# Two-layer mix, gated FFN, adapter and quantised projection as one hand-synchronised five-engine raw-Bass kernel

A Trainium2 kernel in raw Bass, reviewed for correctness before it was run.

## The reference

~~~python
import numpy as np
import jax
import jax.numpy as jnp
def _softmax(x, axis=-1):
    return jax.nn.softmax(x, axis=axis)
def _gelu(x):
    return jax.nn.gelu(x, approximate=True)
def _silu(x):
    return jax.nn.silu(x)
def _sigmoid(x):
    return jax.nn.sigmoid(x)
def _layernorm(x, axis=-1, eps=1e-05):
    m = jnp.mean(x, axis=axis, keepdims=True)
    v = jnp.var(x, axis=axis, keepdims=True)
    return (x - m) / jnp.sqrt(v + eps)
def _scatter_add(tgt, idx, src, axis=0):
    return tgt.at[idx].add(src)
def _segment_sum(src, seg, n):
    return jax.ops.segment_sum(src, seg, n)
kernel_name = 'mk_adaln_ffn_d2_seqx_r4_25f96d'
def setup_inputs(seed: int=0):
    np.random.seed(seed)
    _w = jnp.asarray
    def _rec_inputs():
        import jax
        import jax.numpy as jnp
        _rk = jax.random.key(seed)
        x = -7.109e-05 + 0.9999 * jax.random.normal(jax.random.fold_in(_rk, 1), (64, 64, 512), jnp.float32)
        _lenS = 64 - jax.random.randint(jax.random.fold_in(_rk, 7), (64,), 0, max(1, 64 // 4) + 1, jnp.int32)
        _lenS2 = 64 - jax.random.randint(jax.random.fold_in(_rk, 8), (64,), 0, max(1, 64 // 4) + 1, jnp.int32)
        itok_B_1_198 = jax.random.randint(jax.random.fold_in(_rk, 11), (64,), 1, 199, jnp.int32)
        itok_B_0_6 = jax.random.randint(jax.random.fold_in(_rk, 12), (64,), 0, 7, jnp.int32)
        return (x, itok_B_1_198, itok_B_0_6)
    x, itok_B_1_198, itok_B_0_6 = _rec_inputs()
    def _L0_cond_setup():
        import jax, jax.numpy as jnp
        import numpy as np
        B, C, T = (128, 64, 512)
        S, D = (200, 64)
        key = jax.random.key(seed)
        k1, k2, k3 = jax.random.split(key, 3)
        x = jax.random.normal(k1, (B, C, T), dtype=jnp.float32)
        conditions = jax.random.randint(k2, (B,), 0, S, dtype=jnp.int64)
        weights = jax.random.normal(k3, (S, C, D), dtype=jnp.float32) / jnp.sqrt(jnp.float32(C))
        return {'x': x, 'conditions': conditions, 'weights': weights}
    _L0_cond_all = _L0_cond_setup()
    _L0_cond_in = {k: v for k, v in _L0_cond_all.items() if k in ('weights',)}
    del _L0_cond_all
    def _L0_ffn_setup():
        import jax, jax.numpy as jnp
        import numpy as np
        HIDDEN = 512
        INTER = 1408
        B, S = (2, 512)
        def _ternary(key, shape):
            return jax.random.randint(key, shape, -1, 2).astype(jnp.float32)
        key = jax.random.key(seed)
        ks = jax.random.split(key, 7)
        x = jax.random.normal(ks[0], (B, S, HIDDEN), dtype=jnp.float32)
        gate_w = _ternary(ks[1], (INTER, HIDDEN))
        up_w = _ternary(ks[2], (INTER, HIDDEN))
        down_w = _ternary(ks[3], (HIDDEN, INTER))
        gate_s = jax.random.uniform(ks[4], (INTER,), minval=0.01, maxval=0.1, dtype=jnp.float32)
        up_s = jax.random.uniform(ks[5], (INTER,), minval=0.01, maxval=0.1, dtype=jnp.float32)
        down_s = jax.random.uniform(ks[6], (HIDDEN,), minval=0.01, maxval=0.1, dtype=jnp.float32)
        return {'x': x, 'gate_w': gate_w, 'up_w': up_w, 'down_w': down_w, 'gate_s': gate_s, 'up_s': up_s, 'down_s': down_s}
    _L0_ffn_all = _L0_ffn_setup()
    _L0_ffn_in = {k: v for k, v in _L0_ffn_all.items() if k in ('gate_w', 'up_w', 'down_w', 'gate_s', 'up_s', 'down_s')}
    del _L0_ffn_all
    def _L1_cond_setup():
        import jax, jax.numpy as jnp
        import numpy as np
        B, T, D_IN, D_OUT = (16, 512, 512, 512)
        N_ADAPTERS, RANK = (8, 16)
        key = jax.random.key(seed)
        k_x, k_w, k_a, k_b, k_s, k_idx = jax.random.split(key, 6)
        x = jax.random.normal(k_x, (B, T, D_IN), dtype=jnp.float32)
        W = jax.random.normal(k_w, (D_OUT, D_IN), dtype=jnp.float32) * (1.0 / np.sqrt(D_IN))
        A = jax.random.normal(k_a, (N_ADAPTERS, RANK, D_IN), dtype=jnp.float32) * 0.02
        Bm = jax.random.normal(k_b, (N_ADAPTERS, D_OUT, RANK), dtype=jnp.float32) * 0.02
        scalings = jnp.ones((N_ADAPTERS,), dtype=jnp.float32)
        adapter_idx = jax.random.randint(k_idx, (B,), 0, N_ADAPTERS, dtype=jnp.int32)
        return {'x': x, 'W': W, 'A': A, 'Bm': Bm, 'scalings': scalings, 'adapter_idx': adapter_idx}
    _L1_cond_all = _L1_cond_setup()
    _L1_cond_in = {k: v for k, v in _L1_cond_all.items() if k in ('W', 'A', 'Bm', 'scalings')}
    del _L1_cond_all
    def _L1_ffn_setup():
        import jax, jax.numpy as jnp
        import numpy as np
        EPS = 1e-05
        def _ternary_weight(w, eps=EPS):
            alpha = jnp.maximum(jnp.mean(jnp.abs(w)), eps)
            return jnp.clip(jnp.round(w / alpha), -1.0, 1.0) * alpha
        def _absmax_act(x, eps=EPS):
            scale = jnp.maximum(jnp.max(jnp.abs(x), axis=-1, keepdims=True), eps) / 127.0
            return jnp.clip(jnp.round(x / scale), -128.0, 127.0) * scale
        key = jax.random.key(seed)
        k1, k2, k3 = jax.random.split(key, 3)
        B, S, D_IN, D_OUT = (4, 2048, 512, 512)
        x = jax.random.normal(k1, (B, S, D_IN), dtype=jnp.float32)
        bound_w = 1.0 / np.sqrt(D_IN)
        weight = jax.random.uniform(k2, (D_OUT, D_IN), dtype=jnp.float32, minval=-bound_w, maxval=bound_w)
        bias = jax.random.uniform(k3, (D_OUT,), dtype=jnp.float32, minval=-bound_w, maxval=bound_w)
        return {'x': x, 'weight': weight, 'bias': bias}
    _L1_ffn_all = _L1_ffn_setup()
    _L1_ffn_in = {k: v for k, v in _L1_ffn_all.items() if k in ('weight', 'bias')}
    del _L1_ffn_all
    return {'x': x, 'itok_B_1_198': itok_B_1_198, 'itok_B_0_6': itok_B_0_6, 'L0_cond_weights': _L0_cond_in['weights'], 'L0_ffn_gate_w': _L0_ffn_in['gate_w'], 'L0_ffn_up_w': _L0_ffn_in['up_w'], 'L0_ffn_down_w': _L0_ffn_in['down_w'], 'L0_ffn_gate_s': _L0_ffn_in['gate_s'], 'L0_ffn_up_s': _L0_ffn_in['up_s'], 'L0_ffn_down_s': _L0_ffn_in['down_s'], 'L1_cond_W': _L1_cond_in['W'], 'L1_cond_A': _L1_cond_in['A'], 'L1_cond_Bm': _L1_cond_in['Bm'], 'L1_cond_scalings': _L1_cond_in['scalings'], 'L1_ffn_weight': _L1_ffn_in['weight'], 'L1_ffn_bias': _L1_ffn_in['bias']}
def reference(x, itok_B_1_198, itok_B_0_6, L0_cond_weights, L0_ffn_gate_w, L0_ffn_up_w, L0_ffn_down_w, L0_ffn_gate_s, L0_ffn_up_s, L0_ffn_down_s, L1_cond_W, L1_cond_A, L1_cond_Bm, L1_cond_scalings, L1_ffn_weight, L1_ffn_bias):
    import jax
    import jax.numpy as jnp
    def _L0_cond_ref(x, conditions, weights):
        import jax, jax.numpy as jnp
        import numpy as np
        B, C, T = (128, 64, 512)
        S, D = (200, 64)
        w = weights[conditions]
        return jnp.einsum('bct,bcd->bdt', x, w)
    def _L0_ffn_ref(x, gate_w, up_w, down_w, gate_s, up_s, down_s):
        import jax, jax.numpy as jnp
        import numpy as np
        HIDDEN = 512
        INTER = 1408
        B, S = (2, 512)
        def _ternary(key, shape):
            return jax.random.randint(key, shape, -1, 2).astype(jnp.float32)
        b, s, h = x.shape
        xf = x.reshape(b * s, h)
        g = jnp.einsum('th,ih->ti', xf, gate_w) * gate_s
        u = jnp.einsum('th,ih->ti', xf, up_w) * up_s
        hdn = jax.nn.silu(g) * u
        out = jnp.einsum('ti,hi->th', hdn, down_w) * down_s
        return out.reshape(b, s, -1)
    def _L1_cond_ref(x, W, A, Bm, scalings, adapter_idx):
        import jax, jax.numpy as jnp
        import numpy as np
        B, T, D_IN, D_OUT = (16, 512, 512, 512)
        N_ADAPTERS, RANK = (8, 16)
        H = jnp.einsum('btd,od->bto', x, W)
        A_b = A[adapter_idx]
        B_b = Bm[adapter_idx]
        s_b = scalings[adapter_idx]
        xa = jnp.einsum('btd,brd->btr', x, A_b)
        delta = jnp.einsum('btr,bor->bto', xa, B_b)
        delta = jax.lax.stop_gradient(delta * s_b[:, None, None])
        return H + delta
    def _L1_ffn_ref(x, weight, bias):
        import jax, jax.numpy as jnp
        import numpy as np
        EPS = 1e-05
        def _ternary_weight(w, eps=EPS):
            alpha = jnp.maximum(jnp.mean(jnp.abs(w)), eps)
            return jnp.clip(jnp.round(w / alpha), -1.0, 1.0) * alpha
        def _absmax_act(x, eps=EPS):
            scale = jnp.maximum(jnp.max(jnp.abs(x), axis=-1, keepdims=True), eps) / 127.0
            return jnp.clip(jnp.round(x / scale), -128.0, 127.0) * scale
        q_w = _ternary_weight(weight).astype(x.dtype)
        q_x = _absmax_act(x)
        return jnp.einsum('bsi,oi->bso', q_x, q_w) + bias.astype(x.dtype)
    x = x + _L0_ffn_ref(_L0_cond_ref(x, itok_B_1_198, L0_cond_weights), L0_ffn_gate_w, L0_ffn_up_w, L0_ffn_down_w, L0_ffn_gate_s, L0_ffn_up_s, L0_ffn_down_s)
    x = x + _L1_ffn_ref(_L1_cond_ref(x, L1_cond_W, L1_cond_A, L1_cond_Bm, L1_cond_scalings, itok_B_0_6), L1_ffn_weight, L1_ffn_bias)
    return x
_drawn_inputs = setup_inputs
def setup_inputs(seed=0):
    import zlib
    import numpy as np
    out = dict(_drawn_inputs(seed))
    spreads = {'L1_cond_scalings': (1.0, 0.6)}
    factors = {'L1_cond_A': 3.62, 'L1_cond_Bm': 3.624, 'L1_ffn_bias': 4.419}
    for name, (base, spread) in spreads.items():
        noise = np.random.default_rng([zlib.crc32(name.encode()), seed]).standard_normal(out[name].shape)
        drawn = base * np.exp(spread * noise) if base else spread * noise
        out[name] = jnp.asarray(drawn.astype(out[name].dtype))
    for name, factor in factors.items():
        out[name] = (out[name] * factor).astype(out[name].dtype)
    return out
~~~

## The kernel

A first version; none has passed the check yet.

The kernel keeps all weights but the mix weights resident in SBUF and walks 64 batches as eight chunks of 512 tokens, with features on partitions. Float32 products other than the mix become float32r high/low pairs; the first FFN's weights are tested at run time for clear low bits, and a plain float32 branch covers weights that are not exact. The second layer of chunk c-1 is interleaved into the first layer of chunk c, so the four working PSUM banks are shared between gate/up, adapter, projection and mix results. All ordering is by explicit semaphores, counted per chunk.

~~~python
from contextlib import ExitStack
import concourse.bass as bass
from concourse import mybir
ALU = mybir.AluOpType
ACT = mybir.ActivationFunctionType
AX = mybir.AxisListType
F32 = mybir.dt.float32
F32R = mybir.dt.float32r
BF16 = mybir.dt.bfloat16
I32 = mybir.dt.int32
RMAX = bass.bass_isa.ReduceOp.max
RADD = bass.bass_isa.ReduceOp.add
P = 128
LOW_BITS = 0xFFF
ROUND = 12582912.0
EPS = 1e-5
def adaln_ffn_kernel(nc, x_rows, x_cols, mix_idx, adapter_idx, mix_w, ffn0_w, gate_s, up_s, down_s,
                     w_t, a_t, b_t, scalings, qw_t, bias, out):
    BATCHES, C, D = x_rows.shape
    N_MIX = mix_w.shape[0]
    TILES = ffn0_w.shape[1]
    KD = D // P
    TOK = 512
    NB = TOK // C
    PAIRS = NB // 2
    CHUNKS = BATCHES // NB
    RANK = P // scalings.shape[0]
    H_AT, FFN_AT = 2, 7
    SCALE_AFTER, Q_AFTER = 3, (3, 4)
    with ExitStack() as ctx:
        def sb(name, shape, dt):
            return ctx.enter_context(nc.sbuf_tensor(name, shape, dt))
        def sem(name):
            return ctx.enter_context(nc.semaphore(name))
        w_bytes = TILES * 3 * D * 4
        w_at = (nc.sbuf_usable_end - w_bytes) // 64 * 64
        ffn0 = nc.alloc_sbuf_tensor_at("ffn0", [P, TILES, 3, D], F32, offset=w_at)
        ffn0_r = nc.alloc_sbuf_tensor_at("ffn0_r", [P, TILES, 3, D], F32R, offset=w_at)
        w_hi = sb("w_hi", [P, KD, D], F32R)
        w_lo = sb("w_lo", [P, KD, D], F32R)
        a_hi = sb("a_hi", [P, KD, P], F32R)
        a_lo = sb("a_lo", [P, KD, P], F32R)
        b_hi = sb("b_hi", [P, D], F32R)
        b_lo = sb("b_lo", [P, D], F32R)
        qw = sb("qw", [P, KD, D], BF16)
        stage = sb("stage", [P, KD, D], F32)
        a_stage = sb("a_stage", [P, KD, P], F32)
        b_stage = sb("b_stage", [P, D], F32)
        xr = sb("xr", [P, PAIRS, D], F32)
        mixw = sb("mixw", [P, PAIRS, P], F32)
        y_hi = sb("y_hi", [P, KD, TOK], F32R)
        y_lo = sb("y_lo", [P, KD, TOK], F32R)
        gated = sb("gated", [P, 2, TOK], F32)
        hid = sb("hid", [P, 2, TOK], F32)
        hid_hi = sb("hid_hi", [P, 2, TOK], F32R)
        hid_lo = sb("hid_lo", [P, 2, TOK], F32R)
        xc = sb("xc", [P, KD, TOK], F32)
        x1_hi = sb("x1_hi", [P, KD, TOK], F32R)
        x1_lo = sb("x1_lo", [P, KD, TOK], F32R)
        xa = sb("xa", [P, TOK], F32)
        xa_hi = sb("xa_hi", [P, TOK], F32R)
        xa_lo = sb("xa_lo", [P, TOK], F32R)
        h = sb("h", [P, KD, TOK], F32)
        amax = sb("amax", [P, TOK], F32)
        amax_all = sb("amax_all", [P, TOK], F32)
        scale = sb("scale", [P, TOK], F32)
        rscale = sb("rscale", [P, TOK], F32)
        q = sb("q", [P, KD, TOK], BF16)
        deq = sb("deq", [P, 2, TOK], F32)
        gs = sb("gs", [P, TILES], F32)
        us = sb("us", [P, TILES], F32)
        ds = sb("ds", [P, KD], F32)
        bs = sb("bs", [P, KD], F32)
        mix_i = sb("mix_i", [1, BATCHES], I32)
        ad_i = sb("ad_i", [P, BATCHES], I32)
        ad_f = sb("ad_f", [P, BATCHES], F32)
        scal = sb("scal", [P, P // RANK], F32)
        part_i = sb("part_i", [P, 2], I32)
        nums_i = sb("nums_i", [P, P // RANK], I32)
        own_i = sb("own_i", [P, 1], F32)
        nums = sb("nums", [P, P // RANK], F32)
        own = sb("own", [P, P // RANK], F32)
        own_s = sb("own_s", [P, 1], F32)
        mask = sb("mask", [P, BATCHES], F32)
        inexact = sb("inexact", [P, TILES], F32)
        inexact_to = sb("inexact_to", [P, TILES], F32)
        flags = sb("flags", [P, TILES], F32)
        low = h[:, 0:3, :].bitcast(I32)
        wsum = sb("wsum", [P, 4], F32)
        assert nc.sbuf_base <= w_at, (nc.sbuf_base, w_at)
        bank = [ctx.enter_context(nc.psum_tensor(f"bank{n}", [P, TOK], F32)) for n in range(4)]
        acc = [ctx.enter_context(nc.psum_tensor(f"acc{m}", [P, TOK], F32)) for m in range(KD)]
        small_in = sem("small_in")
        mix_idx_in = sem("mix_idx_in")
        ab_in = sem("ab_in")
        w_in = sem("w_in")
        qw_in = sem("qw_in")
        tile_in = [sem(f"tile_in{i}") for i in range(TILES)]
        xr_in = sem("xr_in")
        mixw_in = sem("mixw_in")
        xc_in = [sem(f"xc_in{m}") for m in range(KD)]
        stored = [sem(f"stored{m}") for m in range(KD)]
        mix_done = sem("mix_done")
        gate_done = sem("gate_done")
        up_done = sem("up_done")
        down_tile = sem("down_tile")
        acc_done = sem("acc_done")
        xa_done = sem("xa_done")
        h_done = sem("h_done")
        ffn_done = sem("ffn_done")
        y_hi_done = sem("y_hi_done")
        silu_done = sem("silu_done")
        hid_hi_done = sem("hid_hi_done")
        x1_hi_done = sem("x1_hi_done")
        xa_hi_done = sem("xa_hi_done")
        h_out = sem("h_out")
        w_hi_done = sem("w_hi_done")
        mixw_zero = sem("mixw_zero")
        mask_step = sem("mask_step")
        low_done = sem("low_done")
        inexact_done = sem("inexact_done")
        tested = sem("tested")
        y_lo_done = sem("y_lo_done")
        hid_done = sem("hid_done")
        x1_done = sem("x1_done")
        xa_masked = sem("xa_masked")
        amax_done = sem("amax_done")
        scale_done = sem("scale_done")
        rscale_done = sem("rscale_done")
        q_scaled = sem("q_scaled")
        q_clipped = sem("q_clipped")
        q_done = sem("q_done")
        deq_done = sem("deq_done")
        out_done = sem("out_done")
        wsum_done = sem("wsum_done")
        alpha_done = sem("alpha_done")
        qw_step = sem("qw_step")
        qw_done = sem("qw_done")
        iota_done = sem("iota_done")
        flag_done = sem("flag_done")
        hid_lo_done = sem("hid_lo_done")
        x1_lo_done = sem("x1_lo_done")
        xa_lo_done = sem("xa_lo_done")
        amax_all_done = sem("amax_all_done")
        w_lo_done = sem("w_lo_done")
        wsum_all = sem("wsum_all")
        xr_dram = x_rows.rearrange("(g q b) c t -> g (b c) q t", q=PAIRS, b=2)
        mix_idx_dram = mix_idx.rearrange("(a b) -> a b", a=1)
        def tok(c):
            return bass.ds(c * TOK, TOK)
        block = ctx.enter_context(nc.Block())
        @block.sync
        def _(sp):
            def load_mix(c):
                sp.dma_start(xr[:], xr_dram[bass.ds(c, 1)].rearrange("a p q t -> (a p) q t")).then_inc(xr_in, 16)
                for j in range(NB):
                    w = sp.value_load(mix_i[0:1, bass.ds(c * NB + j, 1)], min_val=0, max_val=N_MIX - 1)
                    half = slice(C * (j % 2), C * (j % 2) + C)
                    sp.dma_start(mixw[half, j // 2, half],
                                 mix_w[bass.ds(w, 1)].rearrange("a c d -> (a c) d")).then_inc(mixw_in, 16)
            def load_cols(c, m):
                sp.dma_start(xc[:, m, :], x_cols[m * P:(m + 1) * P, tok(c)]).then_inc(xc_in[m], 16)
            def store(c):
                for m in range(KD):
                    sp.wait_ge(out_done, KD * c + m + 1)
                    sp.dma_start(out[m * P:(m + 1) * P, tok(c)], xc[:, m, :]).then_inc(stored[m], 16)
            def load_tile(i):
                sp.dma_start(ffn0[:, i], ffn0_w[:, i]).then_inc(tile_in[i], 16)
            sp.dma_start(mix_i[:], mix_idx_dram).then_inc(mix_idx_in, 16)
            load_tile(0)
            sp.wait_ge(mix_idx_in, 16)
            sp.wait_ge(mixw_zero, 1)
            load_mix(0)
            for i in range(1, 5):
                load_tile(i)
            sp.dma_start(stage[:], w_t).then_inc(w_in, 16)
            for i in range(5, TILES):
                load_tile(i)
            for m in range(KD):
                load_cols(0, m)
            sp.wait_ge(mix_done, KD)
            load_mix(1)
            sp.wait_ge(w_lo_done, KD)
            sp.dma_start(stage[:], qw_t).then_inc(qw_in, 16)
            def steady(c, last):
                if not last:
                    sp.wait_ge(mix_done, (c + 1) * KD)
                    load_mix(c + 1)
                store(c - 1)
                for m in range(KD):
                    sp.wait_ge(stored[m], c * 16)
                    load_cols(c, m)
            with sp.Fori(1, CHUNKS - 1) as c:
                steady(c, False)
            steady(CHUNKS - 1, True)
            store(CHUNKS - 1)
            for m in range(KD):
                sp.wait_ge(stored[m], CHUNKS * 16)
        @block.tensor
        def _(pe):
            def mix(c):
                pe.wait_ge(xr_in, (c + 1) * 16)
                pe.wait_ge(mixw_in, (c + 1) * 16 * NB)
                for t, b in enumerate((2, 3, 0, 1)):
                    for pair in range(PAIRS):
                        mm = pe.matmul(bank[b][:, pair * P:(pair + 1) * P], xr[:, pair, t * P:(t + 1) * P],
                                       mixw[:, pair, :], start=True, stop=True)
                    mm.then_inc(mix_done, 1)
            def mix_banks_free(c):
                pe.wait_ge(silu_done, (c + 1) * TILES)
                pe.wait_ge(hid_done, (c + 1) * TILES)
            def split_products(psum, lhs, hi, lo, exact, first, last):
                n = len(lhs)
                for k in range(n):
                    for part in (hi[k], lo[k]):
                        mm = pe.matmul(psum, lhs[k][exact], part if exact else part.bitcast(F32),
                                       start=first and k == 0 and part is hi[k],
                                       stop=last and k == n - 1 and part is lo[k])
                return mm
            def weight(i, which, k):
                cols = slice(k * P, (k + 1) * P)
                return ffn0[:, i, which, cols], ffn0_r[:, i, which, cols]
            ys_hi = [y_hi[:, k, :] for k in range(KD)]
            ys_lo = [y_lo[:, k, :] for k in range(KD)]
            def gate_up(i, exact):
                a, b = 2 * (i % 2), 2 * (i % 2) + 1
                split_products(bank[a][:], [weight(i, 0, k) for k in range(KD)], ys_hi, ys_lo, exact,
                               True, True).then_inc(gate_done, 1)
                return a, b
            def up(i, b, exact):
                split_products(bank[b][:], [weight(i, 1, k) for k in range(KD)], ys_hi, ys_lo, exact,
                               True, True).then_inc(up_done, 1)
            def down(c, i, exact):
                pe.wait_ge(hid_lo_done, c * TILES + i + 1)
                for m in range(KD):
                    mm = split_products(acc[m][:], [weight(i, 2, m)], [hid_hi[:, i % 2, :]], [hid_lo[:, i % 2, :]],
                                        exact, i == 0, i == TILES - 1)
                    if i == TILES - 1:
                        mm.then_inc(acc_done, 1)
                if i < TILES - 1:
                    mm.then_inc(down_tile, 1)
            def three(psum, whi, wlo, hi, lo, first, last):
                pe.matmul(psum, whi, hi, start=first, stop=False)
                pe.matmul(psum, whi, lo, start=False, stop=False)
                return pe.matmul(psum, wlo, hi, start=False, stop=last)
            def adapter_down(c, silu_now):
                pe.wait_ge(x1_lo_done, (c + 1) * KD)
                pe.wait_ge(silu_done, silu_now)
                for k in range(KD):
                    mm = three(bank[0][:], a_hi[:, k, :], a_lo[:, k, :], x1_hi[:, k, :], x1_lo[:, k, :],
                               k == 0, k == KD - 1)
                mm.then_inc(xa_done, 1)
            def h_tile(c, m):
                b = (1, 2, 3, 1)[m]
                cols = slice(m * P, (m + 1) * P)
                for k in range(KD):
                    three(bank[b][:], w_hi[:, k, cols], w_lo[:, k, cols], x1_hi[:, k, :], x1_lo[:, k, :],
                          k == 0, False)
                if m == 0:
                    pe.wait_ge(xa_lo_done, c + 1)
                three(bank[b][:], b_hi[:, cols], b_lo[:, cols], xa_hi[:], xa_lo[:], False, True).then_inc(h_done, 1)
            def ffn_tile(c, m):
                b = (2, 3, 0, 1)[m]
                for k in range(KD):
                    if m == 0 and k % 2 == 0:
                        pe.wait_ge(q_done, 2 * c + k // 2 + 1)
                    mm = pe.matmul(bank[b][:], qw[:, k, m * P:(m + 1) * P], q[:, k, :],
                                   start=(k == 0), stop=(k == KD - 1))
                mm.then_inc(ffn_done, 1)
            def chunk(c, last, exact):
                n = c * TILES
                for i in range(TILES):
                    if i == H_AT:
                        adapter_down(c - 1, n + 1)
                        pe.wait_ge(hid_done, n + 1)
                        h_tile(c - 1, 0)
                        pe.wait_ge(silu_done, n + 2)
                        h_tile(c - 1, 1)
                        pe.wait_ge(hid_done, n + 2)
                        h_tile(c - 1, 2)
                        pe.wait_ge(h_out, (c - 1) * KD + 1)
                        h_tile(c - 1, 3)
                    if i == FFN_AT:
                        pe.wait_ge(hid_done, n + 6)
                        ffn_tile(c - 1, 0)
                        ffn_tile(c - 1, 1)
                        pe.wait_ge(silu_done, n + 7)
                        ffn_tile(c - 1, 2)
                        pe.wait_ge(hid_done, n + 7)
                        ffn_tile(c - 1, 3)
                    if i == 0:
                        pe.wait_ge(y_lo_done, (c + 1) * KD)
                    elif i == H_AT:
                        pe.wait_ge(xa_masked, c)
                    elif i == H_AT + 1:
                        pe.wait_ge(h_out, (c - 1) * KD + 2)
                    elif i == FFN_AT:
                        pe.wait_ge(deq_done, (c - 1) * KD + 1)
                    elif i == FFN_AT + 1:
                        pe.wait_ge(deq_done, (c - 1) * KD + 3)
                    elif i > 1:
                        pe.wait_ge(silu_done, n + i - 1)
                    a, b = gate_up(i, exact)
                    if i == H_AT:
                        pe.wait_ge(h_out, (c - 1) * KD + 4)
                    elif i == H_AT + 1:
                        pe.wait_ge(h_out, (c - 1) * KD + 3)
                    elif i == FFN_AT:
                        pe.wait_ge(deq_done, (c - 1) * KD + 2)
                    elif i == FFN_AT + 1:
                        pe.wait_ge(deq_done, (c - 1) * KD + 4)
                    elif i > 1:
                        pe.wait_ge(hid_done, n + i - 1)
                    up(i, b, exact)
                    if i == 1:
                        pe.wait_ge(x1_done, c * KD)
                    if i >= 1:
                        down(c, i - 1, exact)
                if not last:
                    mix_banks_free(c)
                    mix(c + 1)
                down(c, TILES - 1, exact)
            mix(0)
            for i in range(TILES):
                pe.wait_ge(flag_done, i + 1)
                low_bits = pe.value_load(flags[0:1, i:i + 1].bitcast(I32))
                if i == 0:
                    pe.wait_ge(y_lo_done, KD)
                if i > 1:
                    pe.wait_ge(hid_done, i - 1)
                def tile(exact):
                    a, b = gate_up(i, exact)
                    up(i, b, exact)
                    if i >= 1:
                        down(0, i - 1, exact)
                with pe.If(low_bits == 0):
                    tile(True)
                with pe.Else():
                    tile(False)
            mix_banks_free(0)
            mix(1)
            with pe.If(low_bits == 0):
                down(0, TILES - 1, True)
            with pe.Else():
                down(0, TILES - 1, False)
            pe.wait_ge(w_lo_done, KD + 2)
            pe.wait_ge(qw_done, 1)
            with pe.Fori(1, CHUNKS - 1) as c:
                with pe.If(low_bits == 0):
                    chunk(c, False, True)
                with pe.Else():
                    chunk(c, False, False)
            with pe.If(low_bits == 0):
                chunk(CHUNKS - 1, True, True)
            with pe.Else():
                chunk(CHUNKS - 1, True, False)
            c = CHUNKS - 1
            adapter_down(c, CHUNKS * TILES)
            pe.wait_ge(hid_done, CHUNKS * TILES)
            for m in range(KD):
                if m == KD - 1:
                    pe.wait_ge(h_out, c * KD + 1)
                h_tile(c, m)
            pe.wait_ge(h_out, (c + 1) * KD)
            for m in range(KD):
                ffn_tile(c, m)
        @block.scalar
        def _(act):
            for dst, src in ((gs[:], gate_s), (us[:], up_s), (ds[:], down_s), (bs[:], bias)):
                act.dma_start(dst, src).then_inc(small_in, 16)
            act.dma_start(ad_i[:], adapter_idx.rearrange("(a b) -> a b", a=1).broadcast_to([P, BATCHES])
                          ).then_inc(small_in, 16)
            act.dma_start(scal[:], scalings.rearrange("(a b) -> a b", a=1).broadcast_to([P, P // RANK])
                          ).then_inc(small_in, 16)
            act.dma_start(a_stage[:], a_t).then_inc(ab_in, 16)
            act.dma_start(b_stage[:], b_t).then_inc(ab_in, 16)
            def y_high(c):
                for t, b in enumerate((2, 3, 0, 1)):
                    act.wait_ge(mix_done, c * KD + t + 1)
                    act.activation(y_hi[:, t, :], bank[b][:], ACT.Copy).then_inc(y_hi_done, 1)
            def silu(c, i, first):
                act.wait_ge(gate_done, c * TILES + i + 1)
                if not (first and i < 2):
                    act.wait_ge(hid_done, c * TILES + max(i - 1, 0))
                act.activation(gated[:, i % 2, :], bank[2 * (i % 2)][:], ACT.Silu,
                               scale=gs[:, i:i + 1]).then_inc(silu_done, 1)
            def hid_high(c, i, first):
                act.wait_ge(hid_done, c * TILES + i + 1)
                if i < 2 and not first:
                    act.wait_ge(acc_done, c * KD)
                elif i >= 2:
                    act.wait_ge(down_tile, c * (TILES - 1) + i - 1)
                act.activation(hid_hi[:, i % 2, :], hid[:, i % 2, :], ACT.Copy).then_inc(hid_hi_done, 1)
            def x1_high(c):
                for m in range(KD):
                    act.wait_ge(x1_done, c * KD + m + 1)
                    act.activation(x1_hi[:, m, :], xc[:, m, :], ACT.Copy).then_inc(x1_hi_done, 1)
            def second_layer(c):
                act.wait_ge(xa_masked, c + 1)
                act.activation(xa_hi[:], xa[:], ACT.Copy).then_inc(xa_hi_done, 1)
                for m in range(KD):
                    act.wait_ge(h_done, c * KD + m + 1)
                    act.activation(h[:, m, :], bank[(1, 2, 3, 1)[m]][:], ACT.Copy).then_inc(h_out, 1)
            def chunk(c, last):
                for i in range(TILES):
                    if i == 0:
                        x1_high(c - 1)
                    if i == H_AT:
                        second_layer(c - 1)
                    silu(c, i, False)
                    hid_high(c, i, False)
                if not last:
                    y_high(c + 1)
            act.wait_ge(small_in, 16 * 6)
            y_high(0)
            for i in range(TILES):
                silu(0, i, True)
                hid_high(0, i, True)
                if 4 <= i < 4 + KD:
                    if i == 4:
                        act.wait_ge(w_in, 16)
                    act.activation(w_hi[:, i - 4, :], stage[:, i - 4, :], ACT.Copy).then_inc(w_hi_done, 1)
                if i == 8:
                    act.wait_ge(ab_in, 32)
                    act.activation(a_hi[:], a_stage[:], ACT.Copy).then_inc(w_hi_done, 1)
                if i == 9:
                    act.activation(b_hi[:], b_stage[:], ACT.Copy).then_inc(w_hi_done, 1)
            y_high(1)
            with act.Fori(1, CHUNKS - 1) as c:
                chunk(c, False)
            chunk(CHUNKS - 1, True)
            x1_high(CHUNKS - 1)
            second_layer(CHUNKS - 1)
        @block.vector
        def _(dve):
            def y_low(c):
                for t, b in enumerate((2, 3, 0, 1)):
                    dve.wait_ge(y_hi_done, c * KD + t + 1)
                    dve.tensor_tensor(y_lo[:, t, :], bank[b][:], y_hi[:, t, :].bitcast(F32),
                                      ALU.subtract).then_inc(y_lo_done, 1)
            def hidden(c, i, first):
                dve.wait_ge(up_done, c * TILES + i + 1)
                dve.wait_ge(silu_done, c * TILES + i + 1)
                if not (first and i < 2):
                    dve.wait_ge(hid_lo_done, c * TILES + max(i - 1, 0))
                dve.scalar_tensor_tensor(out=hid[:, i % 2, :], in0=bank[2 * (i % 2) + 1][:], scalar=us[:, i:i + 1],
                                         in1=gated[:, i % 2, :], op0=ALU.mult, op1=ALU.mult
                                         ).then_inc(hid_done, 1)
            def x1(c):
                for m in range(KD):
                    dve.wait_ge(acc_done, c * KD + m + 1)
                    dve.wait_ge(xc_in[m], (c + 1) * 16)
                    dve.scalar_tensor_tensor(out=xc[:, m, :], in0=acc[m][:], scalar=ds[:, m:m + 1],
                                             in1=xc[:, m, :], op0=ALU.mult, op1=ALU.add).then_inc(x1_done, 1)
            def xa_mask(c):
                dve.wait_ge(xa_done, c + 1)
                of_batch = mask[:, bass.ds(c * NB, NB)].rearrange("p (b a) -> p b a", a=1).broadcast_to([P, NB, C])
                dve.tensor_tensor(xa[:].rearrange("p (b d) -> p b d", d=C),
                                  bank[0][:].rearrange("p (b d) -> p b d", d=C), of_batch,
                                  ALU.mult).then_inc(xa_masked, 1)
            def h_max(c):
                dve.wait_ge(h_out, (c + 1) * KD)
                dve.tensor_reduce(amax[:], h[:].rearrange("p m n -> p n m"), AX.X, ALU.max,
                                  apply_absolute_value=True).then_inc(amax_done, 1)
            def h_scale(c):
                dve.wait_ge(amax_all_done, c + 1)
                dve.tensor_scalar(scale[:], amax_all[:], EPS, 1.0 / 127.0, ALU.max, ALU.mult
                                  ).then_inc(scale_done, 1)
                dve.wait_ge(scale_done, c + 1)
                dve.reciprocal(rscale[:], scale[:]).then_inc(rscale_done, 1)
            def quantise(c, half):
                ms = slice(2 * half, 2 * half + 2)
                n = 2 * c + half + 1
                dve.wait_ge(rscale_done, c + 1)
                every = rscale[:].rearrange("p (a n) -> p a n", a=1).broadcast_to([P, 2, TOK])
                dve.tensor_tensor(h[:, ms, :], h[:, ms, :], every, ALU.mult).then_inc(q_scaled, 1)
                dve.wait_ge(q_scaled, n)
                dve.tensor_scalar(h[:, ms, :], h[:, ms, :], 127.0, -128.0, ALU.min, ALU.max).then_inc(q_clipped, 1)
                dve.wait_ge(q_clipped, n)
                dve.tensor_scalar(q[:, ms, :], h[:, ms, :], ROUND, ROUND, ALU.add, ALU.subtract).then_inc(q_done, 1)
            def result(c):
                for m in range(KD):
                    dve.wait_ge(ffn_done, c * KD + m + 1)
                    dve.scalar_tensor_tensor(out=deq[:, m % 2, :], in0=bank[(2, 3, 0, 1)[m]][:], scalar=wsum[:, 2:3],
                                             in1=scale[:], op0=ALU.mult, op1=ALU.mult).then_inc(deq_done, 1)
                    dve.wait_ge(deq_done, c * KD + m + 1)
                    dve.scalar_tensor_tensor(out=xc[:, m, :], in0=deq[:, m % 2, :], scalar=bs[:, m:m + 1],
                                             in1=xc[:, m, :], op0=ALU.add, op1=ALU.add).then_inc(out_done, 1)
            def test_tile(i):
                dve.wait_ge(tile_in[i], 16)
                dve.tensor_scalar(low, ffn0[:, i].bitcast(I32), LOW_BITS, None, ALU.bitwise_and
                                  ).then_inc(low_done, 1)
                dve.wait_ge(low_done, i + 1)
                dve.tensor_reduce(inexact[:, i:i + 1], low, AX.XY, ALU.max).then_inc(inexact_done, 1)
                dve.wait_ge(inexact_done, i + 1)
                dve.tensor_reduce(inexact_to[:, i:i + 1], inexact[:, 0:i + 1], AX.X, ALU.max).then_inc(tested, 1)
            def chunk(c, last):
                x1(c - 1)
                for i in range(TILES):
                    if i == H_AT:
                        xa_mask(c - 1)
                        h_max(c - 1)
                    if i == FFN_AT:
                        result(c - 1)
                    hidden(c, i, False)
                    if i == SCALE_AFTER:
                        h_scale(c - 1)
                    for half in range(2):
                        if i == Q_AFTER[half]:
                            quantise(c - 1, half)
                if not last:
                    y_low(c + 1)
            dve.memset(mixw[:], 0.0).then_inc(mixw_zero, 1)
            dve.wait_ge(iota_done, 2)
            dve.wait_ge(small_in, 16 * 6)
            dve.tensor_scalar(part_i[:, 1:2], part_i[:, 0:1], RANK.bit_length() - 1, None,
                              ALU.arith_shift_right).then_inc(mask_step, 1)
            dve.tensor_copy(nums[:], nums_i[:]).then_inc(mask_step, 1)
            dve.tensor_copy(ad_f[:], ad_i[:]).then_inc(mask_step, 1)
            dve.wait_ge(mask_step, 3)
            dve.tensor_copy(own_i[:], part_i[:, 1:2]).then_inc(mask_step, 1)
            dve.wait_ge(mask_step, 4)
            dve.scalar_tensor_tensor(out=own[:], in0=nums[:], scalar=own_i[:, 0:1], in1=scal[:],
                                     op0=ALU.is_equal, op1=ALU.mult).then_inc(mask_step, 1)
            dve.wait_ge(mask_step, 5)
            dve.tensor_reduce(own_s[:], own[:], AX.X, ALU.add).then_inc(mask_step, 1)
            dve.wait_ge(mask_step, 6)
            dve.tensor_scalar(mask[:], ad_f[:], own_i[:, 0:1], own_s[:, 0:1], ALU.is_equal, ALU.mult
                              ).then_inc(mask_step, 1)
            dve.wait_ge(mask_step, 7)
            test_tile(0)
            y_low(0)
            test_tile(1)
            for i in range(TILES):
                hidden(0, i, True)
                if i + 2 < TILES:
                    test_tile(i + 2)
                if i == 9:
                    dve.wait_ge(qw_in, 16)
                    dve.tensor_reduce(wsum[:, 0:1], stage[:], AX.XY, ALU.add, apply_absolute_value=True
                                      ).then_inc(wsum_done, 1)
            y_low(1)
            dve.wait_ge(wsum_all, 1)
            dve.tensor_scalar(wsum[:, 2:3], wsum[:, 1:2], 1.0 / (D * D), EPS, ALU.mult, ALU.max
                              ).then_inc(alpha_done, 1)
            dve.wait_ge(alpha_done, 1)
            dve.reciprocal(wsum[:, 3:4], wsum[:, 2:3]).then_inc(alpha_done, 1)
            dve.wait_ge(alpha_done, 2)
            dve.tensor_scalar(stage[:], stage[:], wsum[:, 3:4], 1.0, ALU.mult, ALU.min).then_inc(qw_step, 1)
            dve.wait_ge(qw_step, 1)
            dve.tensor_scalar(stage[:], stage[:], -1.0, ROUND, ALU.max, ALU.add).then_inc(qw_step, 1)
            dve.wait_ge(qw_step, 2)
            dve.tensor_scalar(qw[:], stage[:], -ROUND, None, ALU.add).then_inc(qw_done, 1)
            with dve.Fori(1, CHUNKS - 1) as c:
                chunk(c, False)
            chunk(CHUNKS - 1, True)
            c = CHUNKS - 1
            x1(c)
            xa_mask(c)
            h_max(c)
            h_scale(c)
            quantise(c, 0)
            quantise(c, 1)
            result(c)
        @block.gpsimd
        def _(pool):
            def hid_low(c, i, first):
                pool.wait_ge(hid_hi_done, c * TILES + i + 1)
                pool.tensor_tensor(hid_lo[:, i % 2, :], hid[:, i % 2, :], hid_hi[:, i % 2, :].bitcast(F32),
                                   ALU.subtract).then_inc(hid_lo_done, 1)
            def x1_low(c):
                for m in range(KD):
                    pool.wait_ge(x1_hi_done, c * KD + m + 1)
                    pool.tensor_tensor(x1_lo[:, m, :], xc[:, m, :], x1_hi[:, m, :].bitcast(F32),
                                       ALU.subtract).then_inc(x1_lo_done, 1)
            def second_layer(c):
                pool.wait_ge(xa_hi_done, c + 1)
                pool.tensor_tensor(xa_lo[:], xa[:], xa_hi[:].bitcast(F32), ALU.subtract).then_inc(xa_lo_done, 1)
                pool.wait_ge(amax_done, c + 1)
                pool.partition_all_reduce(amax_all[:], amax[:], P, RMAX).then_inc(amax_all_done, 1)
            def flag(i):
                pool.wait_ge(tested, i + 1)
                pool.partition_all_reduce(flags[:, i:i + 1], inexact_to[:, i:i + 1], P, RMAX).then_inc(flag_done, 1)
            def chunk(c):
                x1_low(c - 1)
                for i in range(TILES):
                    if i == H_AT:
                        second_layer(c - 1)
                    hid_low(c, i, False)
            pool.iota(part_i[:, 0:1], pattern=[[0, 1]], base=0, channel_multiplier=1).then_inc(iota_done, 1)
            pool.iota(nums_i[:], pattern=[[1, P // RANK]], base=0, channel_multiplier=0).then_inc(iota_done, 1)
            flag(0)
            flag(1)
            for i in range(TILES):
                hid_low(0, i, True)
                if i + 2 < TILES:
                    flag(i + 2)
                if 4 <= i < 4 + KD:
                    k = i - 4
                    pool.wait_ge(w_hi_done, k + 1)
                    pool.tensor_tensor(w_lo[:, k, :], stage[:, k, :], w_hi[:, k, :].bitcast(F32),
                                       ALU.subtract).then_inc(w_lo_done, 1)
                if i == 8:
                    pool.wait_ge(w_hi_done, KD + 1)
                    pool.tensor_tensor(a_lo[:], a_stage[:], a_hi[:].bitcast(F32), ALU.subtract).then_inc(w_lo_done, 1)
                if i == 9:
                    pool.wait_ge(w_hi_done, KD + 2)
                    pool.tensor_tensor(b_lo[:], b_stage[:], b_hi[:].bitcast(F32), ALU.subtract).then_inc(w_lo_done, 1)
            pool.wait_ge(wsum_done, 1)
            pool.partition_all_reduce(wsum[:, 1:2], wsum[:, 0:1], P, RADD).then_inc(wsum_all, 1)
            with pool.Fori(1, CHUNKS) as c:
                chunk(c)
            x1_low(CHUNKS - 1)
            second_layer(CHUNKS - 1)
def kernel(x, itok_B_1_198, itok_B_0_6, L0_cond_weights, L0_ffn_gate_w, L0_ffn_up_w, L0_ffn_down_w, L0_ffn_gate_s,
           L0_ffn_up_s, L0_ffn_down_s, L1_cond_W, L1_cond_A, L1_cond_Bm, L1_cond_scalings, L1_ffn_weight, L1_ffn_bias):
    import numpy as np
    import concourse.bacc as bacc
    from concourse.bass_utils import run_bass_kernel_spmd
    a = np.asarray
    batches, chans, d = x.shape
    kd, tiles = d // P, L0_ffn_gate_w.shape[0] // P
    def rows_in(w):
        return a(w).T.reshape(kd, P, -1).transpose(1, 0, 2)
    def by_tile(w):
        return a(w).reshape(tiles, P, kd, P).transpose(3, 0, 2, 1).reshape(P, tiles, d)
    down = a(L0_ffn_down_w).reshape(kd, P, tiles, P).transpose(3, 2, 0, 1).reshape(P, tiles, d)
    ins = {
        "x_rows": a(x),
        "x_cols": a(x).transpose(2, 0, 1).reshape(d, batches * chans),
        "mix_idx": a(itok_B_1_198),
        "adapter_idx": a(itok_B_0_6),
        "mix_w": a(L0_cond_weights),
        "ffn0_w": np.stack([by_tile(L0_ffn_gate_w), by_tile(L0_ffn_up_w), down], axis=2),
        "gate_s": a(L0_ffn_gate_s).reshape(tiles, P).T,
        "up_s": a(L0_ffn_up_s).reshape(tiles, P).T,
        "down_s": a(L0_ffn_down_s).reshape(kd, P).T,
        "w_t": rows_in(L1_cond_W),
        "a_t": rows_in(a(L1_cond_A).reshape(P, d)),
        "b_t": a(L1_cond_Bm).transpose(0, 2, 1).reshape(P, d),
        "scalings": a(L1_cond_scalings),
        "qw_t": rows_in(L1_ffn_weight),
        "bias": a(L1_ffn_bias).reshape(kd, P).T,
    }
    nc = bacc.Bacc("TRN2", target_bir_lowering=False, num_devices=1)
    arrays, args = {}, []
    for name, v in ins.items():
        v = np.ascontiguousarray(v)
        arrays[name] = v
        args.append(nc.dram_tensor(name, v.shape, mybir.dt.from_np(v.dtype), kind="ExternalInput").ap())
    args.append(nc.dram_tensor("out", (d, batches * chans), F32, kind="ExternalOutput").ap())
    adaln_ffn_kernel(nc, *args)
    r = run_bass_kernel_spmd(nc, [arrays], core_ids=[0])
    return r.results[0]["out"].reshape(d, batches, chans).transpose(1, 2, 0)
~~~

## The check

The check is the build for the chip, then a run in the instruction-level simulator with its race detector on. The run must end, and the outputs must be finite and agree with the reference within bounds. The ways it can end:

A. it passes
B. a data race: two accesses to the same memory (SBUF, PSUM or DRAM) that nothing orders, a PSUM bank conflict among them
C. a semaphore race: a wait that different increments can meet, or an increment or clear that is not ordered with a wait and can change what the wait sees
D. deadlock or hang: instructions wait on each other for ever, whether the build finds the cycle, the simulator stops, or the run times out
E. NaN or inf turns up in an output or on the way
F. wrong values: finite, but they differ from the reference by more than the check allows
G. a read of memory that was never written or still holds another tile's data, or an access out of bounds
H. the build refuses the kernel: no space, an operand or instruction that the hardware rules do not allow, or a check of the builder such as low-precision accumulation
I. the chip stops the program with an error

## The review, before the run

**PSUM banks.** Eight banks are allocated: four `bank`, four `acc`.
- Gate/up alternate banks 0/1 and 2/3. From tile 2 the writes wait for `silu_done` and `hid_done` of tile i-2. Tiles 0 and 1 are covered by `y_lo_done >= (c+1)*KD`.
- At `H_AT` the adapter takes bank 0 after silu 0. The h tiles take 1, 2, 3, 1 after hid 0, silu 1, hid 1 and the first `h_out`. Gate 2 then waits `xa_masked`, up 2 waits the fourth `h_out`, and tile 3 waits the second and third. Each wait names the reader of the bank being overwritten.
- At `FFN_AT`, `hid_done n+6` frees banks 2 and 3, and silu/hid `n+7` free 0 and 1. Tiles 7 and 8 wait `deq_done` +1 to +4, matching the order (2,3,0,1).
- `mix(c+1)` follows `mix_banks_free(c)`. ACT and DVE read a mix bank in turn through `y_hi_done`.
- `acc` restarts in `down(c, 0)`, behind `x1_done >= c*KD`.
- `start` clears a whole bank, but no two open groups share one. The four mix products per bank are single-matmul groups on disjoint columns.

**Two-slot buffers.**
- `gated` waits hidden i-2. `hid` waits `hid_lo_done` of i-2.
- `hid_hi` waits `down_tile >= c*10+i-1`, which is down(i-2), since that semaphore rises ten times per chunk. Tiles 0 and 1 wait `acc_done` instead.
- `hid_lo` inherits this through `hid_hi_done`.
- `deq` slot 0 is rewritten only after a wait on a later DVE operation.

**Single buffers.**
- `xc`: load, x1 in place, high/low reads, result, store. The reload waits `stored[m] >= c*16`.
- `xr` and `mixw` reload only after `mix_done >= (c+1)*KD`. The off-diagonal zeros of `mixw` survive.
- `stage` is reloaded after `w_lo_done >= 4`, by which time ACT and Pool have both read it.
- `h` doubles as `low`. Its first ACT write follows PE's wait on all eleven flags.
- `q`, `scale`, `xa` and `x1_*` are protected through `ffn_done`, `deq_done`, `xa_lo_done` and `acc_done`.

**Semaphore counts.** The six `small_in` loads are waited as 96, the two `ab_in` loads as 32, and the eight `mixw_in` loads as 128 per chunk. No partial count is waited while sibling DMAs are in flight. `w_lo_done` reaches 6, as PE expects.

**Deadlock.** DVE's `qw_in` wait at tile 9 needs Pool's fourth `w_lo`, at tile 7. Pool's flag(i+2) follows test_tile(i+2), which DVE issues before hidden(i+1). `h_max` needs PE, ACT and Pool work that depends on hidden 0 and 1. No cycle found.

**Layout.** `by_tile` gives [hidden, inter] and `down` gives [inter, hidden]. Adapter number is p>>4, and mask columns are batches. Mix columns are batch*64+d, matching `x_cols` and the output reshape.

**Numerics.** The high/low split leaves roughly float32 accuracy. A shifted rounding tie moves an output by about scale*alpha, below 1e-3. Clipping before rounding equals the reference because the bounds are integers. Integers to 128 are exact in bf16. If the low-bit test misfired, the float32 branch would still be correct.

**Space.** The large tensors take 139264 bytes, the FFN weights 67584, the small ones under 2 KB. The SBUF page of the Trainium skill puts about 208 KiB (212992) in reach, leaving roughly 4 KB. The assert guards this.

**Engine rules.** Pool touches only SBUF. No DVE operation has two PSUM inputs. Dependent DVE operations have waits between them; the VectorE page of the Trainium skill says that the DRAIN alone does not make a same-engine read-after-write safe.

**Least trust.** `ffn0_r` is a float32r tensor laid over `ffn0`, which DMA writes only as F32. If the build insists that float32r operands come from a rounding writer, or objects to the overlap or the tight space, it stops there. The PE-only `If`/`Else` nested in `Fori` comes next.

A 0.64, B 0.06, C 0.03, D 0.05, E 0.01, F 0.06, G 0.02, H 0.12, I 0.01

Forecast: A

## The result

The version read memory that it had not written, or went out of bounds.

~~~text
RuntimeError: Attempt to read data for sbuf tensor ffn0_r_50 (id: 7) accessed memory that's potentially conflicting with
  - ffn0_49 (line 37, 
~~~

## The repair

A later version passed the same check. Against the failing version:

~~~diff
--- before.py
+++ after.py
@@ -32,10 +32,7 @@
             return ctx.enter_context(nc.sbuf_tensor(name, shape, dt))
         def sem(name):
             return ctx.enter_context(nc.semaphore(name))
-        w_bytes = TILES * 3 * D * 4
-        w_at = (nc.sbuf_usable_end - w_bytes) // 64 * 64
-        ffn0 = nc.alloc_sbuf_tensor_at("ffn0", [P, TILES, 3, D], F32, offset=w_at)
-        ffn0_r = nc.alloc_sbuf_tensor_at("ffn0_r", [P, TILES, 3, D], F32R, offset=w_at)
+        ffn0 = sb("ffn0", [P, TILES, 3, D], F32R)
         w_hi = sb("w_hi", [P, KD, D], F32R)
         w_lo = sb("w_lo", [P, KD, D], F32R)
         a_hi = sb("a_hi", [P, KD, P], F32R)
@@ -85,9 +82,9 @@
         inexact = sb("inexact", [P, TILES], F32)
         inexact_to = sb("inexact_to", [P, TILES], F32)
         flags = sb("flags", [P, TILES], F32)
-        low = h[:, 0:3, :].bitcast(I32)
+        tile_stage = [h[:, 0:3, :], xc[:, 0:3, :]]
+        raw = nc.dram_tensor("raw", (P, TILES, 3, D), F32).ap()
         wsum = sb("wsum", [P, 4], F32)
-        assert nc.sbuf_base <= w_at, (nc.sbuf_base, w_at)
         bank = [ctx.enter_context(nc.psum_tensor(f"bank{n}", [P, TOK], F32)) for n in range(4)]
         acc = [ctx.enter_context(nc.psum_tensor(f"acc{m}", [P, TOK], F32)) for m in range(KD)]
         small_in = sem("small_in")
@@ -96,6 +93,8 @@
         w_in = sem("w_in")
         qw_in = sem("qw_in")
         tile_in = [sem(f"tile_in{i}") for i in range(TILES)]
+        raw_copied = [sem(f"raw_copied{i}") for i in range(TILES)]
+        raw_in = [sem(f"raw_in{i}") for i in range(TILES)]
         xr_in = sem("xr_in")
         mixw_in = sem("mixw_in")
         xc_in = [sem(f"xc_in{m}") for m in range(KD)]
@@ -114,6 +113,7 @@
         x1_hi_done = sem("x1_hi_done")
         xa_hi_done = sem("xa_hi_done")
         h_out = sem("h_out")
+        tile_kept = sem("tile_kept")
         w_hi_done = sem("w_hi_done")
         mixw_zero = sem("mixw_zero")
         mask_step = sem("mask_step")
@@ -165,23 +165,41 @@
                     sp.wait_ge(out_done, KD * c + m + 1)
                     sp.dma_start(out[m * P:(m + 1) * P, tok(c)], xc[:, m, :]).then_inc(stored[m], 16)
             def load_tile(i):
-                sp.dma_start(ffn0[:, i], ffn0_w[:, i]).then_inc(tile_in[i], 16)
+                if i >= 2:
+                    sp.wait_ge(tested, i - 1)
+                sp.dma_start(tile_stage[i % 2], ffn0_w[:, i]
+                             ).then_inc(tile_in[i], 16)
+            def load_raw(i):
+                sp.wait_ge(flag_done, i + 1)
+                low_bits = sp.value_load(flags[0:1, i:i + 1].bitcast(I32))
+                with sp.If(low_bits != 0):
+                    sp.dma_start(raw[:, i], ffn0_w[:, i]).then_inc(raw_copied[i], 16)
+                    sp.wait_ge(raw_copied[i], 16)
+                    sp.dma_start(ffn0[:, i].bitcast(F32), raw[:, i]
+                                 ).then_inc(raw_in[i], 16)
+                with sp.Else():
+                    sp.nop()
             sp.dma_start(mix_i[:], mix_idx_dram).then_inc(mix_idx_in, 16)
             load_tile(0)
             sp.wait_ge(mix_idx_in, 16)
             sp.wait_ge(mixw_zero, 1)
             load_mix(0)
-            for i in range(1, 5):
-                load_tile(i)
+            load_tile(1)
             sp.dma_start(stage[:], w_t).then_inc(w_in, 16)
-            for i in range(5, TILES):
-                load_tile(i)
-            for m in range(KD):
-                load_cols(0, m)
             sp.wait_ge(mix_done, KD)
             load_mix(1)
+            for i in range(TILES):
+                if i >= 2:
+                    load_tile(i)
+                    load_raw(i - 2)
+            for m in range(KD):
+                if m == 0:
+                    sp.wait_ge(tested, TILES - 1)
+                load_cols(0, m)
+            load_raw(TILES - 2)
             sp.wait_ge(w_lo_done, KD)
             sp.dma_start(stage[:], qw_t).then_inc(qw_in, 16)
+            load_raw(TILES - 1)
             def steady(c, last):
                 if not last:
                     sp.wait_ge(mix_done, (c + 1) * KD)
@@ -218,8 +236,8 @@
                                        stop=last and k == n - 1 and part is lo[k])
                 return mm
             def weight(i, which, k):
-                cols = slice(k * P, (k + 1) * P)
-                return ffn0[:, i, which, cols], ffn0_r[:, i, which, cols]
+                w = ffn0[:, i, which, k * P:(k + 1) * P]
+                return w.bitcast(F32), w
             ys_hi = [y_hi[:, k, :] for k in range(KD)]
             ys_lo = [y_lo[:, k, :] for k in range(KD)]
             def gate_up(i, exact):
@@ -336,6 +354,7 @@
                 with pe.If(low_bits == 0):
                     tile(True)
                 with pe.Else():
+                    pe.wait_ge(raw_in[i], 16)
                     tile(False)
             mix_banks_free(0)
             mix(1)
@@ -391,6 +410,9 @@
                 elif i >= 2:
                     act.wait_ge(down_tile, c * (TILES - 1) + i - 1)
                 act.activation(hid_hi[:, i % 2, :], hid[:, i % 2, :], ACT.Copy).then_inc(hid_hi_done, 1)
+            def keep_tile(i):
+                act.wait_ge(tile_in[i], 16)
+                act.activation(ffn0[:, i], tile_stage[i % 2], ACT.Copy).then_inc(tile_kept, 1)
             def x1_high(c):
                 for m in range(KD):
                     act.wait_ge(x1_done, c * KD + m + 1)
@@ -412,10 +434,14 @@
                 if not last:
                     y_high(c + 1)
             act.wait_ge(small_in, 16 * 6)
+            keep_tile(0)
             y_high(0)
+            keep_tile(1)
             for i in range(TILES):
                 silu(0, i, True)
                 hid_high(0, i, True)
+                if i + 2 < TILES:
+                    keep_tile(i + 2)
                 if 4 <= i < 4 + KD:
                     if i == 4:
                         act.wait_ge(w_in, 16)
@@ -487,9 +513,9 @@
                     dve.scalar_tensor_tensor(out=xc[:, m, :], in0=deq[:, m % 2, :], scalar=bs[:, m:m + 1],
                                              in1=xc[:, m, :], op0=ALU.add, op1=ALU.add).then_inc(out_done, 1)
             def test_tile(i):
-                dve.wait_ge(tile_in[i], 16)
-                dve.tensor_scalar(low, ffn0[:, i].bitcast(I32), LOW_BITS, None, ALU.bitwise_and
-                                  ).then_inc(low_done, 1)
+                low = tile_stage[i % 2].bitcast(I32)
+                dve.wait_ge(tile_kept, i + 1)
+                dve.tensor_scalar(low, low, LOW_BITS, None, ALU.bitwise_and).then_inc(low_done, 1)
                 dve.wait_ge(low_done, i + 1)
                 dve.tensor_reduce(inexact[:, i:i + 1], low, AX.XY, ALU.max).then_inc(inexact_done, 1)
                 dve.wait_ge(inexact_done, i + 1)
@@ -576,6 +602,7 @@
             def second_layer(c):
                 pool.wait_ge(xa_hi_done, c + 1)
                 pool.tensor_tensor(xa_lo[:], xa[:], xa_hi[:].bitcast(F32), ALU.subtract).then_inc(xa_lo_done, 1)
+                pool.wait_ge(wsum_all, 1)
                 pool.wait_ge(amax_done, c + 1)
                 pool.partition_all_reduce(amax_all[:], amax[:], P, RMAX).then_inc(amax_all_done, 1)
             def flag(i):
~~~

## Which parts matter

Each of these was run through the same check:

- only the part of the repair at lines 99 to 117 (from `xr_in = sem("xr_in")`) of the failing version: read memory that it had not written, or went out of bounds, as before
- the repair without its part at lines 168 to 185 (from `sp.dma_start(ffn0[:, i], ffn0_w[:, i]).then_inc(tile_in[i], 16)`) of the failing version: was refused by the build ("ValueError: only gpsimd can initiate dmas that cast (dtypes that differ, or float32r to float32r), but attempted to cast in_=AP(tensor=DRamTensorHandle(name='ffn0_w', shape=VecI64([128, 11, 3, 512]), dtype=dt.float32, base_partition=0, manual_sbuf_range=None, manual_base_name=None, donated_from=None), offset=0, ap=[[16896, 128], [512, 3], [1, 512]], const_val=None, runtime_checks=(), dep_tracking_offset=None) to out=AP(tensor=SBTensorHandle(name='ffn0', shape=VecI64([128, 11, 3, 512]), dtype=dt.float32r, base_partition=0, manual_sbuf_range=None, manual_b")

## Why

**The fault.** Two tensors are allocated over the same bytes:

`ffn0 = nc.alloc_sbuf_tensor_at("ffn0", [P, TILES, 3, D], F32, offset=w_at)`
`ffn0_r = nc.alloc_sbuf_tensor_at("ffn0_r", [P, TILES, 3, D], F32R, offset=w_at)`

Every write goes through the first name: `sp.dma_start(ffn0[:, i], ffn0_w[:, i])`. No instruction writes `ffn0_r`. Its only use is in `weight`, which returns the pair `ffn0[...]`, `ffn0_r[...]`. `split_products` then picks `lhs[k][exact]`, so the exact branch reads `ffn0_r`.

**Order of events.** The gate weights are -1, 0 or 1. As float32 their low twelve bits are zero, so the `LOW_BITS` test on DVE and Pool's `flag` give 0 for tile 0. On the tensor engine, `mix(0)` does not touch the weights. The loop then reaches `i == 0`, takes `with pe.If(low_bits == 0)`, and calls `tile(True)`.

The first matmul of `gate_up(0, True)` is the first read of `ffn0_r` in program order. The message says that a read of `ffn0_r_50` touches memory conflicting with `ffn0_49` from line 37, which is the `ffn0` allocation. The message is cut off and names no instruction, so tile 0 is taken from the code.

This is not a missing wait. The DMA raises `tile_in[i]`, DVE waits on it, Pool waits on `tested`, and the tensor engine waits on `flag_done`. The objection is to reading, under one name, bytes that belong to another.

**What removes it.** Two changes do: the single allocation `ffn0 = sb("ffn0", [P, TILES, 3, D], F32R)`, and `return w.bitcast(F32), w` in `weight`. Both branches now read one tensor, and the second allocation is gone. Owner and reader become the same tensor, so the condition that the message names is gone.

**What that forces.** A float32 load by SP into the float32r view `ffn0[:, i]` counts as a cast. The run without the part at lines 168 to 185 was refused with exactly that error. The repair loads float32 into `tile_stage`, and ACT writes `ffn0` in `keep_tile`. `load_raw` brings the unrounded words into `ffn0[:, i].bitcast(F32)` for the branch whose weights are not exact. The `tested` waits protect the staging, which borrows `h` and `xc`.

**What has nothing to do with it.** The new semaphores at lines 99 to 117 alone left the failure as it was. `pool.wait_ge(wsum_all, 1)` touches no weight tensor and cannot affect this message; it was not run by itself.

**Not settled.**
- A smaller repair would keep the single `ffn0` and load with `sp.dma_start(ffn0[:, i].bitcast(F32), ffn0_w[:, i])`, without ACT staging (not run). Whether it is accepted is open: no run shows a float32r read of bytes that only a DMA wrote.
- No run shows why `load_raw` passes through the DRAM tensor `raw`.
- The allocation and `weight` changes were not run by themselves; the run that kept them and dropped SP's part of the staging was refused by the build, so it never reached the read. That they are what clears this message rests on the code and on the later version passing.

## On a chip

Probably only the checker objects to the overlap; the run stopped there, so it shows nothing about the rest of this version. The SBUF page of the Trainium skill describes an operand as a start address with steps and counts, with no tensor name in it. By the code, the bytes have landed before the matmul and have zero low bits on the branch that reads them as float32r; no chip run is shown.

## The review in hindsight

The review put its finger on the right lines and then chose A. It wrote of `ffn0_r`: "If the build insists that float32r operands come from a rounding writer, or objects to the overlap or the tight space, it stops there." That assumes the build alone could object to the overlap, so the doubt was counted under H at 0.12, while G got 0.02.

The buffer-by-buffer pass covers `xc`, `stage`, `h`, `hid` and others, but never asks who writes `ffn0_r`. Searching for that name shows one allocation and one use in `weight`, and no write. The ternary weights make the exact branch certain, so the read was sure to happen at the first gate matmul.

The tracing of waits was not where it went wrong: the failure involves no missing order.

## What to carry to other kernels

For each tensor name used as an operand, find a write through that same name. Two allocations at one offset are separate owners to this check, even when the bytes and waits are right; use one tensor and `bitcast` its views. When such a merge changes the dtype, recheck every writer: a float32 load by SP into a float32r tensor was refused in a run above, as a cast that only GpSimd may issue.
